# A change to a kernel

A Trainium2 kernel in Tile. Each change is traced through the code before it is run; then its result is given, and at the end why.

## The inputs

From the reference program:

~~~python
kernel_name = 'mk_gnn_resnorm_d2_gnn_r8_6564ee'
_drawn_inputs = setup_inputs
def setup_inputs(seed: int=0):
    np.random.seed(seed)
    _w = jnp.asarray
    def _rec_inputs():
        import jax
        import jax.numpy as jnp
        _gk = jax.random.key(seed)
        x = -0.000202 + 1 * jax.random.normal(jax.random.fold_in(_gk, 1), (12500, 256), jnp.float32)
        src = jax.random.randint(jax.random.fold_in(_gk, 2), (200000,), 0, 12500, jnp.int32)
        dst = jax.random.randint(jax.random.fold_in(_gk, 3), (200000,), 0, 12500, jnp.int32)
        _o = jnp.argsort(dst, stable=True)
        src = src[_o]
        dst = dst[_o]
        return (x, src, dst)
    x, src, dst = _rec_inputs()
    def _L0_gnn_setup():
        import jax, jax.numpy as jnp
        import numpy as np
        N_NODES = 3125
        N_EDGES = 50000
        D = 256
        key = jax.random.key(seed)
        k1, k2, k3, k4, k5 = jax.random.split(key, 5)
        feat = jax.random.normal(k1, (N_NODES, D), dtype=jnp.float32)
        src = jax.random.randint(k2, (N_EDGES,), 0, N_NODES, dtype=jnp.int32)
        dst = jax.random.randint(k3, (N_EDGES,), 0, N_NODES, dtype=jnp.int32)
        a = float(np.sqrt(6.0 / (D + D)))
        W1 = jax.random.uniform(k4, (D, D), minval=-a, maxval=a, dtype=jnp.float32)
        W2 = jax.random.uniform(k5, (D, D), minval=-a, maxval=a, dtype=jnp.float32)
        b = jnp.zeros((D,), dtype=jnp.float32)
        return {'feat': feat, 'W1': W1, 'W2': W2, 'b': b, 'src': src, 'dst': dst}
    _L0_gnn_all = _L0_gnn_setup()
    _L0_gnn_in = {k: v for k, v in _L0_gnn_all.items() if k in ('W1', 'W2', 'b')}
    del _L0_gnn_all
    def _L1_gnn_setup():
        import jax, jax.numpy as jnp
        import numpy as np
        N_NODES = 12500
        N_EDGES = 200000
        IN_DIM = 256
        OUT_DIM = 256
        key = jax.random.key(seed)
        k1, k2, k3 = jax.random.split(key, 3)
        x = jax.random.normal(k1, (N_NODES, IN_DIM), dtype=jnp.float32)
        limit = 0.1 * np.sqrt(6.0 / (IN_DIM + OUT_DIM))
        W = jax.random.uniform(k2, (OUT_DIM, IN_DIM), dtype=jnp.float32, minval=-limit, maxval=limit)
        b = jnp.zeros((OUT_DIM,), dtype=jnp.float32)
        edge_index = jax.random.randint(k3, (2, N_EDGES), 0, N_NODES, dtype=jnp.int64)
        return {'x': x, 'W': W, 'b': b, 'edge_index': edge_index}
    _L1_gnn_all = _L1_gnn_setup()
    _L1_gnn_in = {k: v for k, v in _L1_gnn_all.items() if k in ('W', 'b')}
    del _L1_gnn_all
    return {'x': x, 'src': src, 'dst': dst, 'L0_gnn_W1': _L0_gnn_in['W1'], 'L0_gnn_W2': _L0_gnn_in['W2'], 'L0_gnn_b': _L0_gnn_in['b'], 'L1_gnn_W': _L1_gnn_in['W'], 'L1_gnn_b': _L1_gnn_in['b']}
def setup_inputs(seed=0):
    import zlib
    import numpy as np
    out = dict(_drawn_inputs(seed))
    spreads = {'L0_gnn_b': (0.0, 0.8), 'L1_gnn_b': (0.0, 0.1)}
    factors = {'L0_gnn_W2': 3.893}
    for name, (base, spread) in spreads.items():
        noise = np.random.default_rng([zlib.crc32(name.encode()), seed]).standard_normal(out[name].shape)
        drawn = base * np.exp(spread * noise) if base else spread * noise
        out[name] = jnp.asarray(drawn.astype(out[name].dtype))
    for name, factor in factors.items():
        out[name] = (out[name] * factor).astype(out[name].dtype)
    return out
~~~

## The kernel

This version passes the check below. Parts that the changes do not touch are left out, as marked.

~~~python
import math
from contextlib import ExitStack
import numpy as np
import concourse.bass as bass
import concourse.tile as tile
from concourse import mybir
from concourse._compat import with_exitstack
from concourse.masks import make_identity
F32 = mybir.dt.float32
F16 = mybir.dt.float16
I32 = mybir.dt.int32
ALU = mybir.AluOpType
AF = mybir.ActivationFunctionType
AX = mybir.AxisListType
PS = bass.MemoryType.PSUM
DR = bass.MemoryType.DRAM
N = 12500
E = 200000
D = 256
P = 128
NT = (N + P - 1) // P
NPAD = NT * P
NCH = (E + P - 1) // P
NQ = (NCH + P - 1) // P
LOSC = 2048.0
BIG = 3.6e9
# ... lines 27 to 33 stand in the diff
KS = 68
GB = 4
PB = 4
PC = 18
PCAP = PC * P
NG = 25
NS = 32 * NT
def rows_of(t):
    return min(P, N - t * P)
# ... lines 43 to 79 left out
def gnn_kernel(ctx, tc, x, src, dst, W1, W2, b0, W, b1, c_base, c_iota, c_tri, c_triu, c_ej, c_off, c_low, c_pid, out):
    nc = tc.nc
    V, A, T_, G_ = nc.vector, nc.scalar, nc.tensor, nc.gpsimd
    cp = ctx.enter_context(tc.tile_pool(name="const", bufs=1))
    dp = ctx.enter_context(tc.tile_pool(name="dram", bufs=1, space=DR))
    tab1 = dp.tile([N, 2 * D], F16, name="tab1")
    tab2 = dp.tile([N, 2 * D], F16, name="tab2")
    x1d = dp.tile([N, D], F32, name="x1d")
    ident = cp.tile([P, P], F32, name="ident")
    make_identity(nc, ident)
    ident16 = cp.tile([P, P], F16, name="ident16")
    V.tensor_copy(ident16, ident)
    iota16 = cp.tile([P, 512], F16, name="iota16")
    triu16 = cp.tile([P, P], F16, name="triu16")
    triu = cp.tile([P, P], F32, name="triu")
    ej = cp.tile([P, 4, NG], F16, name="ej")
    low = cp.tile([P, PC, PC], F16, name="low")
    iota1 = cp.tile([P, P], F16, name="iota1")
    iotab = cp.tile([P, NT], F16, name="iotab")
    off = cp.tile([P, PB, PC], F32, name="off")
    base = cp.tile([P, 1], F32, name="base")
    pid1 = cp.tile([P, 1], F32, name="pid1")
    ones = cp.tile([P, 1], F32, name="ones")
    V.memset(ones, 1.0)
    ones16 = cp.tile([P, 1], F16, name="ones16")
    V.memset(ones16, 1.0)
    nc.scalar.dma_start(base, c_base)
    nc.scalar.dma_start(pid1, c_pid)
    nc.scalar.dma_start(triu, c_triu)
    V.tensor_scalar(pid1, pid1, 1.0, None, op0=ALU.add)
    V.tensor_copy(triu16, triu)
    nc.scalar.dma_start(off, c_off.rearrange("p (a b) -> p a b", a=PB))
    w1s = cp.tile([P, 2, D], F32, name="w1s")
    nc.scalar.dma_start(w1s, W1.rearrange("(k p) n -> p k n", p=P))
    w2s = cp.tile([P, 2, D], F32, name="w2s")
    nc.scalar.dma_start(w2s, W2.rearrange("(k p) n -> p k n", p=P))
    wts = cp.tile([P, 2, D], F32, name="wts")
    b0s = cp.tile([P, D], F32, name="b0s")
    nc.scalar.dma_start(b0s, b0[None, :].to_broadcast([P, D]))
    b1s = cp.tile([P, D], F32, name="b1s")
    nc.scalar.dma_start(b1s, b1[None, :].to_broadcast([P, D]))
    NSEG = NP1 // SEG
    NPE = NT - NP2
# ... lines 123 to 131 left out
    r2k = cp.tile([P, NT], F32, name="r2k")
    rlo = cp.tile([P, NT], F32, name="rlo")
    mask = cp.tile([P, NT], F32, name="mask")
    deg = cp.tile([P, NT], F32, name="deg")
    V.memset(deg, 0.0)
    rdeg = cp.tile([P, NT], F32, name="rdeg")
    bfac = cp.tile([P, NT], F32, name="bfac")
    eps = cp.tile([P, 1], F32, name="eps")
    V.memset(eps, 1e-5)
    mxs = cp.tile([P, NT], F32, name="mxs")
    V.memset(mxs, 0.0)
    bad = cp.tile([1, 1], I32, name="bad")
    TG = 7
    Tt = [cp.tile([P, min(TG, NT - t0), 2 * D], F16, name=f"T{t0}") for t0 in range(0, NT, TG)]
    V.memset(Tt[-1][64:], 0.0)
    def trow(b):
        return Tt[b // TG][:, b % TG]
    def pairs(ap, g, h):
        return ap[:, :, None, :].to_broadcast([P, g, h, 2])
    def iot(ap, g, h):
# ... lines 152 to 162 stand in the diff
        V.tensor_scalar(iotab, iota[:, :NT], 512.0, None, op0=ALU.subtract)
        V.tensor_scalar(iota1, iota[:, :P], 1.0, None, op0=ALU.add)
        ejf = p1.tile([P, 4 * NG], F32, name="ejf")
        nc.scalar.dma_start(ejf, c_ej)
        G_.tensor_copy(ej.rearrange("p a b -> p (a b)"), ejf)
        lowf = p1.tile([P, PC * PC], F32, name="lowf")
        nc.scalar.dma_start(lowf, c_low)
        G_.tensor_copy(low.rearrange("p a b -> p (a b)"), lowf)
        wl = p1.tile([P, 2, D], F32, name="wl")
# ... lines 172 to 187 left out
        V.tensor_tensor(out=halves(cmp)[:ECH], in0=pairs(dsf, ns, NT // 2)[:ECH], in1=iot(iota16[:, :NT], ns, NT // 2)[:ECH],
                        op=ALU.is_lt)
        cps = hp.tile([1, NT], F32, name="cps")
        for i in range(ns):
            T_.matmul(cps, ones16[:ECH], cmp[:ECH, i], start=(i == 0), stop=(i == ns - 1))
        sf = p1.tile([1, NT], F32, name="sf")
        V.tensor_scalar(sf, cps, float(SMP), float(SMP), op0=ALU.mult, op1=ALU.subtract)
        V.tensor_scalar(sf, sf, 0.0, None, op0=ALU.max)
# ... lines 196 to 201 stand in the diff
            full = min(P, E // P - q * P)
            sl = p0.tile([P, P], I32, name="sl")
            if full < nr:
                V.memset(sl[:nr], 0)
                tail = E - (q * P + full) * P
                nc.sync.dma_start(sl[full:nr, :tail], src[E - tail:][None, :])
# ... lines 208 to 221 left out
            for g0 in range(0, nr, 16):
                g = min(16, nr - g0)
                ohh = ohp.tile([P, 16, NT], F16, name="ohh")
                ohl = ohp.tile([P, 16, P], F16, name="ohl")
                V.tensor_tensor(out=halves(ohh[:, :g]), in0=iot(iota16[:, :NT], g, NT // 2),
                                in1=pairs(hl[:, 0, g0:g0 + g], g, NT // 2), op=ALU.is_equal)
                V.tensor_tensor(out=halves(ohl[:, :g]), in0=iot(iota16[:, :P], g, 64),
                                in1=pairs(hl[:, 1, g0:g0 + g], g, 64), op=ALU.is_equal)
                for i in range(g):
# ... lines 231 to 266 stand in the diff
        mv = np_.tile([P, 2], F32, name="mv")
        V.bn_aggr(mv[:R], st[:R])
        rs = np_.tile([P, 1], F32, name="rs")
        A.activation(rs[:R], mv[:R, 1:2], AF.Sqrt, bias=eps[:R])
        V.reciprocal(rs[:R], rs[:R])
        return mv, rs
    def node1(np_, zps, ops, xt, rS, mk, R):
        z1 = np_.tile([P, D], F32, name="z1")
# ... lines 275 to 283 stand in the diff
            T_.matmul(ops_[:R], zT[:, 2 + h, :R], w2s[:, h], start=False, stop=(h == 1))
# ... lines 285 to 296 stand in the diff
        return z, mv, rs
# ... lines 298 to 310 stand in the diff
        return o
    with tc.tile_pool(name="gath", bufs=4) as gp, tc.tile_pool(name="mp", bufs=11) as mp, \
# ... lines 313 to 324 stand in the diff
            c = slice(t, t + 1)
            xt = np_.tile([P, D], F32, name="xt", tag="xt")
            nc.sync.dma_start(xt[:R], x[t * P:t * P + R])
            V.tensor_scalar(mask[:R, c], deg[:R, c], 0.5, None, op0=ALU.is_gt)
            sl = np_.tile([P, D], F32, name="slo", tag="e")
# ... lines 330 to 336 stand in the diff
            A.copy(row[:R, 0], x1t[:R])
            d = np_.tile([P, D], F32, name="dif", tag="z1")
            V.tensor_tensor(out=d[:R], in0=x1t[:R], in1=row[:R, 0], op=ALU.subtract)
            A.activation(row[:R, 1], d[:R], AF.Copy, scale=LOSC)
            nc.sync.dma_start(x1d[t * P:t * P + R], x1t[:R])
            nc.sync.dma_start(tab2[t * P:t * P + R], row[:R].rearrange("p a d -> p (a d)"))
        def fn2(t, S):
            R = rows_of(t)
            c = slice(t, t + 1)
            x1t = np_.tile([P, D], F32, name="x1l", tag="xt")
            nc.sync.dma_start(x1t[:R], x1d[t * P:t * P + R])
            V.tensor_scalar(rdeg[:R, c], deg[:R, c], 1.0, None, op0=ALU.add)
            V.reciprocal(rdeg[:R, c], rdeg[:R, c])
            V.tensor_tensor(out=bfac[:R, c], in0=rdeg[:R, c], in1=deg[:R, c], op=ALU.mult)
            sl = np_.tile([P, D], F32, name="slo2", tag="e")
# ... lines 352 to 358 stand in the diff
            if not chain:
# ... lines 360 to 365 stand in the diff
            dl = o1.tile([P, P], I32, name="sdl_")
            nc.sync.dma_start(sl[:KS], src[bass.ds(rv, KS * P)].rearrange("(c e) -> c e", e=P))
            chain.append(nc.sync.dma_start(dl[:KS], dst[bass.ds(rv, KS * P)].rearrange("(c e) -> c e", e=P)))
            sf = o1.tile([P, P], F32, name="ssf")
            A.copy(sf[:KS], sl[:KS])
            df = o1.tile([P, P], F16, name="sdf")
            V.tensor_scalar(df[:KS], dl[:KS], base[:KS], float(s * SEG * P), op0=ALU.subtract, op1=ALU.subtract)
            ps = tps.tile([P, P], F32, name="pt", tag="pt")
            T_.transpose(ps[:, :KS], sf[:KS], ident[:KS, :KS])
            V.tensor_copy(srcI[:, s * KS:(s + 1) * KS], ps[:, :KS])
            pd = tps.tile([P, P], F16, name="pd", tag="pt")
            T_.transpose(pd[:, :KS], df[:KS], ident16[:KS, :KS])
            V.tensor_copy(drelP[:, s * KS:(s + 1) * KS], pd[:, :KS, None].to_broadcast([P, KS, 2]))
        def pool_stream(lay, nseg):
# ... lines 380 to 386 stand in the diff
                wb = 32 * max(WIN[k][1] - WIN[k][0] + 1 for k in range(k0, k0 + GB))
                m = mp.tile([P, GB, MW], F16, name="M")
                V.tensor_tensor(out=halves(m[:, :, :wb]), in0=iot(iota16[:, :wb], GB, wb // 2),
                                in1=pairs(drelP[:, c0:c0 + GB], GB, wb // 2), op=ALU.is_equal)
                M[s, b] = m
                rt = gp.tile([P, GB, 2 * D], F16, name="rowt")
                Rw[s, b] = rt
                for i in range(GB):
                    G_.indirect_dma_start(out=rt[:, i], out_offset=None, in_=tab[:, :],
                                          in_offset=bass.IndirectOffsetOnAxis(ap=srcI[:, c0 + i:c0 + i + 1], axis=0),
                                          bounds_check=N - 1, oob_is_err=False)
            def degs(s, i):
                t = s * SEG + i
                dg = tps.tile([P, 1], F32, name="dg", tag="pt")
                for blk in range(4 * i, 4 * i + 4):
                    for k in range(FIRST[blk], LAST[blk] + 1):
                        o = 32 * (blk - WIN[k][0])
                        T_.matmul(dg[32 * (blk % 4):32 * (blk % 4) + 32], M[s, k // GB][:, k % GB, o:o + 32], ones16,
                                  start=(k == FIRST[blk]), stop=(k == LAST[blk]))
                V.tensor_copy(deg[:, t:t + 1], dg)
            def back(s, b):
                for i in range(GB):
                    k = b * GB + i
                    for blk in range(WIN[k][0], WIN[k][1] + 1):
                        t, j = s * SEG + blk // 4, blk % 4
                        if t not in S:
                            S[t] = sp.tile([P, 2 * D], F32, name="S")
                        o = 32 * (blk - WIN[k][0])
                        T_.matmul(S[t][32 * j:32 * j + 32], M[s, b][:, i, o:o + 32], Rw[s, b][:, i],
                                  start=(k == FIRST[blk]), stop=(k == LAST[blk]))
            items = [(s, b) for s in range(nseg) for b in range(NB)]
            tile_last = [max(LAST[4 * i + j] for j in range(4)) // GB for i in range(SEG)]
            LA = 4
            for n in range(len(items) + LA):
                if n < len(items):
                    s, b = items[n]
                    if lay == 0 and b == 0:
                        L.append(lambda s=s: seg_prep(s))
                    L.append(lambda s=s, b=b: front(s, b))
                    if lay == 0:
                        for i in range(SEG):
                            if tile_last[i] == b:
                                L.append(lambda s=s, i=i: degs(s, i))
                if n >= LA:
                    s, b = items[n - LA]
# ... lines 432 to 438 stand in the diff
        prep = {}
        def pe_load(pb):
            n = bsize(pb)
            sI = o2.tile([P, PB, PC], I32, name="psI")
            dI = o2.tile([P, PB, PC], I32, name="pdI")
# ... lines 444 to 452 left out
        def pe_prep(pb):
            t0 = NP2 + pb * PB
# ... lines 455 to 476 left out
            code = o2.tile([P, PB, PC], F32, name="pcode")
            V.scalar_tensor_tensor(code, q["s"], 1024.0, dl, op0=ALU.mult, op1=ALU.add)
            V.scalar_tensor_tensor(code, code, 1.0, off, op0=ALU.add, op1=ALU.add)
            V.tensor_tensor(out=code, in0=code, in1=v, op=ALU.mult)
            rk = o2.tile([P, PB, PC], F32, name="prk")
# ... lines 482 to 488 stand in the diff
                            op=ALU.is_equal)
            pf = tps.tile([P, NT], F32, name="pf", tag="pt")
            for c in range(PC):
                T_.matmul(pf, triu16, oh[:, c, :NT], start=(c == 0), stop=(c == PC - 1))
# ... lines 493 to 499 stand in the diff
            V.tensor_tensor(out=eq, in0=eq, in1=low, op=ALU.mult)
# ... lines 501 to 511 stand in the diff
            V.tensor_tensor(out=halves(ohr), in0=iot(iota16[:, :32], PC, 16), in1=pairs(rP, PC, 16), op=ALU.is_equal)
# ... lines 513 to 524 stand in the diff
            A.copy(dslP[:, n], dd[:, :, None].to_broadcast([P, NG, 2]))
        def pe_ovf(pb):
            q = prep[pb]
            sc = o1.tile([P, PB, PC], F32, name="psc")
            V.scalar_tensor_tensor(sc, q["rk"], 31.5, q["code"], op0=ALU.is_gt, op1=ALU.mult)
            m8 = o1.tile([P, 8], F32, name="pm8")
            V.max(out=m8, in_=sc.rearrange("p a b -> p (a b)"))
            pr = o1.tile([P, 8], F32, name="ppr")
            cn = o1.tile([P, 1], F32, name="pcn")
            V.tensor_scalar(pr, m8, 0.5, None, op0=ALU.is_gt)
            V.tensor_reduce(cn, pr, axis=AX.X, op=ALU.add)
            po = tps.tile([P, 1], F32, name="po", tag="pt")
            T_.matmul(po, triu, cn, start=True, stop=True)
            sb = o1.tile([P, 1], F32, name="psb")
            V.tensor_copy(sb, po)
            KO = 4
            oo = o1.tile([P, KO, P], F32, name="poo")
            for k in range(KO):
                V.tensor_scalar(oo[:, k], iota16[:, :P], sb, float(k), op0=ALU.subtract, op1=ALU.is_equal)
            pc = tps.tile([P, 1], F32, name="pc", tag="pt")
            for k in range(KO):
                T_.matmul(pc, oo[:, k], m8[:, k:k + 1], start=(k == 0), stop=(k == KO - 1))
            ci = o1.tile([P, 1], I32, name="pci")
            V.tensor_scalar(ci, pc, 1.0, None, op0=ALU.subtract)
            cm = o1.tile([P, 1], I32, name="pcm")
            V.tensor_scalar(cm, pc, 1.0, 0.0, op0=ALU.subtract, op1=ALU.max)
            V.tensor_single_scalar(ovS[:, pb:pb + 1], cm, 10, op=ALU.logical_shift_right)
            V.tensor_single_scalar(cm, ci, 1023, op=ALU.bitwise_and)
            V.tensor_copy(ovD[:, pb], cm.to_broadcast([P, 2]))
            prep.pop(pb)
        ov = {}
        def ov_gather(lay, pb):
            g = o1.tile([P, 2 * D], F16, name="ovg")
            G_.indirect_dma_start(out=g, out_offset=None, in_=(tab1 if lay == 0 else tab2)[:, :],
                                  in_offset=bass.IndirectOffsetOnAxis(ap=ovS[:, pb:pb + 1], axis=0),
                                  bounds_check=N - 1, oob_is_err=False)
            m = o1.tile([P, 1, PB * P], F16, name="ovm")
            V.tensor_tensor(out=halves(m), in0=iot(iota16, 1, PB * P // 2), in1=pairs(ovD[:, pb:pb + 1], 1, PB * P // 2),
                            op=ALU.is_equal)
            ov[pb] = (g, m)
        ex = {}
        HG = ((0, 13), (13, NG))
        def expand(n, h):
            g0, g1 = HG[h]
            s0, s1 = P * g0, min(P * g1, NS)
            bc = o2.tile([P, 13 * P], F16, name="bc", bufs=3)
            nc.sync.dma_start(bc[:, :s1 - s0], ssl[n].rearrange("b r -> (b r)")[s0:s1][None, :].to_broadcast([P, s1 - s0]))
            V.tensor_scalar(bc[:, :s1 - s0], bc[:, :s1 - s0], pid1, None, op0=ALU.is_equal)
            od = o2.tile([P, 13, P], F16, name="od", bufs=2)
# ... lines 574 to 577 left out
        def pe_deg(n, h):
            pb, i = divmod(n, PB)
            t = NP2 + n
            bc, od = ex[n, h]
            g0, g1 = HG[h]
            if h == 0:
                dgp[n] = tps.tile([P, 2], F32, name="dg2", tag="pt")
            for g in range(g0, g1):
                K = min(P, (NT - 4 * g) * 32)
                T_.matmul(dgp[n][:, h:h + 1], od[:K, g - g0], ones16[:K], start=(g == g0), stop=(g == g1 - 1 and h == 0))
            if h == 1:
                T_.matmul(dgp[n][:, 1:2], ov[pb][1][:, 0, i * P:(i + 1) * P], ones16, start=False, stop=True)
                V.tensor_reduce(deg[:, t:t + 1], dgp.pop(n), axis=AX.X, op=ALU.add)
        cur = {}
        def group(n, g, ei):
            h = int(g >= HG[1][0])
            bc, od = ex[n, h]
            g0 = HG[h][0]
            K = min(P, (NT - 4 * g) * 32)
            gp_ = gps.tile([P, 2 * D], F32, name="Gp")
            for j in range(4):
                b = 4 * g + j
                if b < NT:
                    T_.matmul(gp_[32 * j:32 * j + 32], bc[:, 32 * b - P * g0:32 * b - P * g0 + 32], trow(b), start=True, stop=True)
            gs = gsb.tile([P, 2 * D], F16, name="Gs")
            if ei:
                V.tensor_copy(gs[:K], gp_[:K])
            else:
                A.copy(gs[:K], gp_[:K])
            if g == 0:
                cur[n] = spe.tile([P, 2 * D], F32, name="Spe")
            T_.matmul(cur[n], od[:K, g - g0], gs[:K], start=(g == 0), stop=False)
        def finish(lay, n):
            pb, i = divmod(n, PB)
# ... lines 612 to 641 stand in the diff
            tot = sum(map(len, streams))
            for _ in range(tot):
                c = min((k for k in range(len(streams)) if pos[k] < len(streams[k])),
                        key=lambda k: (pos[k] + 0.5) / len(streams[k]))
                out_.append(streams[c][pos[c]])
                pos[c] += 1
            return out_
        def flags():
# ... lines 650 to 659 left out
            T_.matmul(fp, ones, fs, start=True, stop=True)
            f2 = o1.tile([1, 2], F32, name="f2")
            V.tensor_scalar(f2[:, 0:1], fp[:, 0:1], P * NT - 0.5, None, op0=ALU.is_lt)
# ... lines 663 to 669 stand in the diff
            g = min(TG, NT - t0)
            gf = g if t0 + g < NT else g - 1
# ... lines 672 to 681 stand in the diff
    rd = dp.tile([N, 1], F32, name="rd")
    flag = nc.values_load(bad[0:1, 0:1], min_val=0, max_val=1)
    NF = NT - 1
    with tc.If(flag > 0):
        with tc.tile_pool(name="f", bufs=1) as f, tc.tile_pool(name="fz", bufs=1, space=PS) as fz, \
                tc.tile_pool(name="fo", bufs=1, space=PS) as fo, tc.tile_pool(name="fq", bufs=1, space=PS) as fq:
# ... lines 688 to 698 left out
            def prep(o, R):
                xt = f.tile([P, D], F32, name="fx")
# ... lines 701 to 712 left out
            def edges():
                with tc.For_i(0, E, ECH) as o:
# ... lines 715 to 724 left out
                    A = f.tile([P, P], F32, name="fA")
# ... lines 726 to 751 left out
            def fin1(o, R):
                xt = f.tile([P, D], F32, name="fx")
# ... lines 754 to 756 left out
                S = f.tile([P, C], F32, name="fS")
                nc.sync.dma_start(S[:R], sl(acc, o, R))
                mk = f.tile([P, 1], F32, name="fmk")
# ... lines 760 to 766 stand in the diff
                nc.sync.dma_start(sl(ytab, o, R), y[:R])
            def fin2(o, R):
                xt = f.tile([P, C], F32, name="fx2")
                nc.sync.dma_start(xt[:R], sl(ytab, o, R))
                S = f.tile([P, C], F32, name="fS")
                nc.sync.dma_start(S[:R], sl(acc, o, R))
                g1 = f.tile([P, 1], F32, name="fg1")
                nc.vector.tensor_scalar(g1[:R], S[:R, D:], 1.0, None, op0=ALU.add)
# ... lines 775 to 781 stand in the diff
            each_tile(fin1)
            each_tile(clear)
            edges()
            each_tile(fin2)
_INS = ["x", "src", "dst", "L0_gnn_W1", "L0_gnn_W2", "L0_gnn_b", "L1_gnn_W", "L1_gnn_b"]
_OUTS = [((N, D), "float32")]
def kernel(**inputs):
# ... lines 789 to 798 left out
    for name, a in arrays.items():
        args.append(nc.dram_tensor(name, a.shape, _mybir.dt.from_np(a.dtype), kind="ExternalInput").ap())
    for i, (shape, dtype) in enumerate(_OUTS):
        dt = _mybir.dt.from_np(np.dtype(dtype))
        args.append(nc.dram_tensor(f"out_{i}_dram", shape, dt, kind="ExternalOutput").ap())
# ... lines 804 to 808 left out
~~~

## The check

Each version is built for the chip and then run in the instruction-level simulator with its race detector on. The run must end, and the outputs must be finite and agree with the reference within bounds. A version can fail by a data race, a semaphore race, a deadlock, NaN or inf, wrong values, a read of memory that it has not written, or a refusal by the build. The simulator fills memory that was never written with NaN and refuses most reads of bytes that still belong to an earlier tile. Tile gives a tile its slot at its first write; tiles of one tag take their slots in the order in which the code first writes them, while other ready work may be reordered; a deadlock over slots is found when the kernel is built. The race detector takes semaphore waits and drains, with what follows from them, as order. Queue order serves between TensorE's matmuls and transposes, except in the row-tile case below; on another engine it does not order a compute instruction's write after an earlier compute instruction's read, whatever the distance. It also counts as data races, when nothing orders them, two engines on one PSUM bank and 32-partition quadrant, reads included; two matmuls from different row tiles of one tiling mode into one bank and quadrant; and two Pool instructions in which different Q7 cores both read or both write the same 16 partitions, the cores being counted from each operand's start partition. A wait on an engine's compute instruction covers its earlier compute instructions. Most reads of SBUF or PSUM bytes last written under another tensor's name are refused, padding included.

## Change 1, to the kernel above

~~~diff
--- before.py
+++ after.py
@@ -27,7 +27,13 @@
 ECH = 125
 SMP = 32
 DBG = {}
+XB = 6
 SEG = 4
+NPIECE = 8
+NBUILD = 11
+LEAD = 5
+DV1 = 0.35
+DV2 = 0.45
 ZSIG = 5.0
 NP1 = 56
 NP2 = 48
@@ -152,11 +158,28 @@
         return ap.rearrange("p (h t) -> p h t", t=2)[:, None].to_broadcast([P, g, h, 2])
     def halves(ap):
         return ap.rearrange("p c (h t) -> p c h t", t=2)
-    with tc.tile_pool(name="p0", bufs=2) as p0, \
-            tc.tile_pool(name="p1", bufs=1) as p1, \
-            tc.tile_pool(name="oh", bufs=3) as ohp, \
-            tc.tile_pool(name="p0ps", bufs=2, space=PS) as pp, \
-            tc.tile_pool(name="hps", bufs=1, space=PS) as hp:
+    xs = ExitStack()
+    xload = xs.enter_context(tc.tile_pool(name="xload", bufs=XB))
+    sqp = xs.enter_context(tc.tile_pool(name="sqp", bufs=1))
+    sqj = sqp.tile([P, D], F16, name="sqj")
+    xg = {}
+    def load_x(t0):
+        g = min(TG, NT - t0)
+        xt = xload.tile([P, TG, D], F32, name="xg")
+        gf = g if t0 + g < NT else g - 1
+        nc.scalar.dma_start(xt[:, :gf], x[t0 * P:(t0 + gf) * P].rearrange("(g p) d -> p g d", p=P))
+        if gf < g:
+            nc.scalar.dma_start(xt[:N - (NT - 1) * P, gf], x[(NT - 1) * P:N])
+        xg[t0] = xt
+    def square_x(t0):
+        for i in range(min(TG, NT - t0)):
+            t = t0 + i
+            R = rows_of(t)
+            A.activation(sqj[:R], xg[t0][:R, i], AF.Square, accum_out=mxs[:R, t:t + 1])
+    xgroups = list(range(0, NT, TG))
+    with tc.tile_pool(name="p1", bufs=1) as p1, \
+            tc.tile_pool(name="pps", bufs=2, space=PS) as pp, \
+            tc.tile_pool(name="cps", bufs=1, space=PS) as hp:
         iota = p1.tile([P, 512], F32, name="iota")
         nc.sync.dma_start(iota, c_iota)
         V.tensor_copy(iota16, iota)
@@ -196,6 +219,12 @@
         V.tensor_scalar(starts[:, :NT], sf, float(E - PCAP), None, op0=ALU.min)
         V.tensor_scalar(starts[:, NT:], sf[:, :NP1].rearrange("p (a b) -> p a b", b=SEG)[:, :, 0], float(E - KS * P), None,
                         op0=ALU.min)
+    with tc.tile_pool(name="p0", bufs=2) as p0, \
+            tc.tile_pool(name="oh", bufs=3) as ohp, \
+            tc.tile_pool(name="p0ps", bufs=2, space=PS) as pp, \
+            tc.tile_pool(name="hps", bufs=1, space=PS) as hp:
+        for t0 in xgroups[:XB]:
+            load_x(t0)
         hist = hp.tile([P, NT], F32, name="hist")
         for q in range(NQ):
             nr = min(P, NCH - q * P)
@@ -231,36 +260,46 @@
                     k = q * P + g0 + i
                     ne = min(P, E - k * P)
                     T_.matmul(hist, ohl[:ne, i], ohh[:ne, i], start=(k == 0), stop=(k == NCH - 1))
+            if q < XB:
+                square_x(xgroups[q])
         V.tensor_scalar(r, hist, 1.0, None, op0=ALU.max)
         A.activation(r, r, AF.Sqrt)
         V.reciprocal(r, r)
         V.tensor_scalar(r2k, r, LOSC, None, op0=ALU.mult)
         V.tensor_scalar(rlo, r, 1.0 / LOSC, None, op0=ALU.mult)
-    with tc.tile_pool(name="tb", bufs=4) as tb, tc.tile_pool(name="xload", bufs=3) as xload:
-        for t0 in range(0, NT, TG):
-            g = min(TG, NT - t0)
-            xt = xload.tile([P, TG, D], F32, name="xg")
-            gf = g if t0 + g < NT else g - 1
-            nc.sync.dma_start(xt[:, :gf], x[t0 * P:(t0 + gf) * P].rearrange("(g p) d -> p g d", p=P))
-            if gf < g:
-                nc.sync.dma_start(xt[:N - (NT - 1) * P, gf], x[(NT - 1) * P:N])
-            for i in range(g):
+    with tc.tile_pool(name="tb", bufs=4) as tb:
+        for t0 in xgroups:
+            late = t0 not in xg
+            if late:
+                load_x(t0)
+            for i in range(min(TG, NT - t0)):
                 t = t0 + i
                 R = rows_of(t)
-                sq = tb.tile([P, D], F16, name="sq")
-                A.activation(sq[:R], xt[:R, i], AF.Square, accum_out=mxs[:R, t:t + 1])
+                xt = xg[t0][:, i]
                 row = trow(t)
-                A.activation(row[:R, :D], xt[:R, i], AF.Copy, scale=r[:R, t:t + 1])
+                A.activation(row[:R, :D], xt[:R], AF.Copy, scale=r[:R, t:t + 1])
                 y2 = tb.tile([P, D], F32, name="y2")
-                G_.tensor_scalar(y2[:R], xt[:R, i], r2k[:R, t:t + 1], None, op0=ALU.mult)
+                if t % 2:
+                    A.activation(y2[:R], xt[:R], AF.Copy, scale=r2k[:R, t:t + 1])
+                else:
+                    V.tensor_scalar(y2[:R], xt[:R], r2k[:R, t:t + 1], None, op0=ALU.mult)
                 V.scalar_tensor_tensor(row[:R, D:], row[:R, :D], -LOSC, y2[:R], op0=ALU.mult, op1=ALU.add)
-                nc.scalar.dma_start(tab1[t * P:t * P + R], row[:R])
+                nc.sync.dma_start(tab1[t * P:t * P + R], row[:R])
+            if late:
+                square_x(t0)
+    xs.close()
     def transposes(pool, dstt, srcs, R):
-        ps = pool.tile([P, len(srcs) * 2, P], F32, name="zTp", tag="zTp")
+        ps = pool.tile([P, len(srcs) * 2, P], F32, name="zTp", tag="zm")
         for j, s in enumerate(srcs):
             for h in range(2):
                 T_.transpose(ps[:, 2 * j + h, :R], s[:R, h * P:(h + 1) * P], ident[:R, :R])
         A.copy(dstt[:, :, :R], ps[:, :, :R])
+    def drain(gen):
+        try:
+            while True:
+                next(gen)
+        except StopIteration as s_:
+            return s_.value
     def ln_stats(np_, z, R):
         st = np_.tile([P, 6], F32, name="st")
         V.bn_stats(st[:R], z[:R])
@@ -275,9 +314,11 @@
         V.tensor_tensor(out=z1[:R], in0=xt[:R], in1=rS[:R], op=ALU.add)
         z2 = np_.tile([P, D], F32, name="z2")
         V.tensor_tensor(out=z2[:R], in0=xt[:R], in1=rS[:R], op=ALU.mult)
+        yield
         zT = np_.tile([P, 4, P], F32, name="zT", tag="zT")
         transposes(zps, zT, [z1, z2], R)
-        ops_ = ops.tile([P, D], F32, name="mm", tag="mm")
+        yield
+        ops_ = ops.tile([P, D], F32, name="mm", tag="zm")
         for h in range(2):
             T_.matmul(ops_[:R], zT[:, h, :R], w1s[:, h], start=(h == 0), stop=False)
         for h in range(2):
@@ -285,12 +326,14 @@
         e = np_.tile([P, D], F32, name="e", tag="e")
         V.scalar_tensor_tensor(e[:R], ops_[:R], mk, b0s[:R], op0=ALU.mult, op1=ALU.add)
         V.scalar_tensor_tensor(e[:R], e[:R], 0.01, e[:R], op0=ALU.mult, op1=ALU.max)
+        yield
         sq = np_.tile([P, D], F16, name="sqe")
         ss = np_.tile([P, 1], F32, name="ss")
         A.activation(sq[:R], e[:R], AF.Square, accum_out=ss[:R])
         A.activation(ss[:R], ss[:R], AF.Sqrt)
         V.tensor_scalar(ss[:R], ss[:R], 1e-12, None, op0=ALU.max)
         V.reciprocal(ss[:R], ss[:R])
+        yield
         z = np_.tile([P, D], F32, name="z", tag="z")
         V.scalar_tensor_tensor(z[:R], e[:R], ss[:R], xt[:R], op0=ALU.mult, op1=ALU.add)
         mv, rs = ln_stats(np_, z, R)
@@ -298,13 +341,16 @@
     def node2(np_, zps, ops, x1t, S2, rd, bf, R):
         zT = np_.tile([P, 2, P], F32, name="zT2", tag="zT")
         transposes(zps, zT, [S2], R)
-        mm = ops.tile([P, D], F32, name="mm", tag="mm")
+        yield
+        mm = ops.tile([P, D], F32, name="mm", tag="zm")
         for h in range(2):
             T_.matmul(mm[:R], zT[:, h, :R], wts[:, h], start=(h == 0), stop=(h == 1))
+        yield
         u = np_.tile([P, D], F32, name="u", tag="z1")
         V.scalar_tensor_tensor(u[:R], b1s[:R], bf, x1t[:R], op0=ALU.mult, op1=ALU.add)
         z = np_.tile([P, D], F32, name="zz", tag="z")
         V.scalar_tensor_tensor(z[:R], mm[:R], rd, u[:R], op0=ALU.mult, op1=ALU.add)
+        yield
         mv, rs = ln_stats(np_, z, R)
         o = np_.tile([P, D], F32, name="o", tag="z2")
         V.tensor_scalar(o[:R], z[:R], mv[:R, 0:1], rs[:R], op0=ALU.subtract, op1=ALU.mult)
@@ -313,12 +359,11 @@
             tc.tile_pool(name="node", bufs=2) as np_, \
             tc.tile_pool(name="one", bufs=1) as o1, \
             tc.tile_pool(name="two", bufs=2) as o2, \
-            tc.tile_pool(name="gsb", bufs=2) as gsb, \
+            tc.tile_pool(name="gsb", bufs=3) as gsb, \
             tc.tile_pool(name="sps", bufs=2, space=PS) as sp, \
             tc.tile_pool(name="spe", bufs=1, space=PS) as spe, \
-            tc.tile_pool(name="gps", bufs=2, space=PS) as gps, \
+            tc.tile_pool(name="gps", bufs=3, space=PS) as gps, \
             tc.tile_pool(name="zps", bufs=1, space=PS) as zps, \
-            tc.tile_pool(name="ops", bufs=1, space=PS) as ops, \
             tc.tile_pool(name="tps", bufs=1, space=PS) as tps:
         def fn1(t, S):
             R = rows_of(t)
@@ -330,7 +375,9 @@
             A.activation(sl[:R], S[:R, D:], AF.Copy, scale=rlo[:R, c])
             rS = np_.tile([P, D], F32, name="rS", tag="z")
             V.scalar_tensor_tensor(rS[:R], S[:R, :D], r[:R, c], sl[:R], op0=ALU.mult, op1=ALU.add)
-            z, mv, rs = node1(np_, zps, ops, xt, rS, mask[:R, c], R)
+            yield
+            z, mv, rs = yield from node1(np_, zps, zps, xt, rS, mask[:R, c], R)
+            yield
             x1t = np_.tile([P, D], F32, name="x1t", tag="z2")
             V.tensor_scalar(x1t[:R], z[:R], mv[:R, 0:1], rs[:R], op0=ALU.subtract, op1=ALU.mult)
             row = np_.tile([P, 2, D], F16, name="row2")
@@ -352,7 +399,8 @@
             A.activation(sl[:R], S[:R, D:], AF.Copy, scale=1.0 / LOSC)
             S2 = np_.tile([P, D], F32, name="S2", tag="z")
             V.tensor_tensor(out=S2[:R], in0=S[:R, :D], in1=sl[:R], op=ALU.add)
-            o = node2(np_, zps, ops, x1t, S2, rdeg[:R, c], bfac[:R, c], R)
+            yield
+            o = yield from node2(np_, zps, zps, x1t, S2, rdeg[:R, c], bfac[:R, c], R)
             nc.sync.dma_start(out[t * P:t * P + R], o[:R])
         chain = []
         def start_reg(i, top):
@@ -360,6 +408,14 @@
                 return nc.sync.value_load(starts[0:1, i:i + 1], min_val=0, max_val=top)
             with tc.issue_after(chain[-1].ins):
                 return nc.sync.value_load(starts[0:1, i:i + 1], min_val=0, max_val=top)
+        gens = {}
+        def step(t):
+            g = gens.get(t)
+            if g is not None and next(g, 0) == 0:
+                gens.pop(t)
+        def begin(t, g):
+            gens[t] = g
+            step(t)
         def seg_prep(s):
             rv = start_reg(NT + s, E - KS * P)
             sl = o1.tile([P, P], I32, name="ssl_")
@@ -380,7 +436,7 @@
             tab = tab1 if lay == 0 else tab2
             fn = fn1 if lay == 0 else fn2
             NB = KS // GB
-            M, Rw, S, L = {}, {}, {}, []
+            M, Rw, S, L, pend = {}, {}, {}, [], []
             def front(s, b):
                 k0 = b * GB
                 c0 = s * KS + k0
@@ -432,7 +488,12 @@
                     L.append(lambda s=s, b=b: back(s, b))
                     for i in range(SEG):
                         if tile_last[i] == b:
-                            L.append(lambda s=s, i=i: fn(s * SEG + i, S.pop(s * SEG + i)))
+                            L.append(lambda t=s * SEG + i: begin(t, fn(t, S.pop(t))))
+                            pend += [t_ for t_ in [s * SEG + i] for _ in range(NPIECE)]
+                    if pend:
+                        t = pend.pop(0)
+                        L.append(lambda t=t: step(t))
+            L.extend(lambda t=t: step(t) for t in pend)
             return L
         def bsize(pb):
             return min(PB, NPE - pb * PB)
@@ -482,7 +543,7 @@
             if n < PB:
                 V.memset(rk, 0.0)
             q.update(b=bP, b16=b16, l=lP, dp=dP, code=code, rk=rk)
-        def pe_rank(pb, i):
+        def pe_build(pb, i):
             q = prep[pb]
             oh = o1.tile([P, PC, NT], F16, name="pohb")
             V.tensor_tensor(out=halves(oh[:, :, :NT]), in0=iot(iotab, PC, NT // 2), in1=pairs(q["b"][:, i], PC, NT // 2),
@@ -493,7 +554,10 @@
             rs = o1.tile([P, PC], F32, name="prs")
             jk = o1.tile([P, NT], F16, name="pjk")
             for c in range(PC):
+                if c % 3 == 0:
+                    yield
                 V.scalar_tensor_tensor(jk, pf, 1.0, oh[:, c, :NT], op0=ALU.mult, op1=ALU.mult, accum_out=rs[:, c:c + 1])
+            yield
             eq = o1.tile([P, PC, PC], F16, name="peq")
             V.tensor_tensor(out=halves(eq), in0=iot(q["b16"][:, i], PC, PC // 2), in1=pairs(q["b"][:, i], PC, PC // 2),
                             op=ALU.is_equal)
@@ -501,11 +565,8 @@
             wr = o1.tile([P, PC], F32, name="pwr")
             V.tensor_reduce(wr, eq, axis=AX.X, op=ALU.add)
             V.tensor_tensor(out=q["rk"][:, i], in0=wr, in1=rs, op=ALU.add)
-            q["oh"] = oh
-        def pe_slots(pb, i):
-            q = prep[pb]
+            yield
             n = pb * PB + i
-            oh = q["oh"]
             rP = o1.tile([P, PC, 2], F16, name="prP")
             V.tensor_copy(rP, q["rk"][:, i, :, None].to_broadcast([P, PC, 2]))
             ohr = o1.tile([P, PC, 32], F16, name="pohr")
@@ -513,12 +574,14 @@
             rh = o1.tile([P, PC, 64], F16, name="prh")
             V.tensor_tensor(out=halves(rh[:, :, :32]), in0=halves(ohr), in1=pairs(q["l"][:, i], PC, 16), op=ALU.mult)
             V.tensor_tensor(out=halves(rh[:, :, 32:]), in0=halves(ohr), in1=pairs(q["dp"][:, i], PC, 16), op=ALU.mult)
+            yield
             sd = tps.tile([P, 64], F32, name="sd", tag="pt")
             for c in range(PC):
                 T_.matmul(sd[:NT], oh[:, c, :NT], rh[:, c], start=(c == 0), stop=(c == PC - 1))
             s16 = o2.tile([P, 64], F16, name="ps16")
             A.copy(s16[:NT], sd[:NT])
             nc.sync.dma_start(ssl[n], s16[:NT, :32])
+            yield
             dd = tps.tile([P, NG], F32, name="dd", tag="pt")
             for j in range(4):
                 T_.matmul(dd[32 * j:32 * j + 32], s16[:NT, 32:], ej[:NT, j], start=True, stop=True)
@@ -612,30 +675,49 @@
             g, m = ov[pb]
             S = cur.pop(n)
             T_.matmul(S, m[:, 0, i * P:(i + 1) * P], g, start=False, stop=True)
-            (fn1 if lay == 0 else fn2)(NP2 + n, S)
+            begin(NP2 + n, (fn1 if lay == 0 else fn2)(NP2 + n, S))
+        builds = {}
+        def bstep(n):
+            g = builds.get(n)
+            if g is None:
+                g = builds[n] = pe_build(*divmod(n, PB))
+            next(g, None)
         def pe_stream(lay, order, build, dvf):
-            fronts, groups = [], []
+            todo = []
             for n in order:
-                pb, i = divmod(n, PB)
-                f = []
                 if n in build:
+                    pb, i = divmod(n, PB)
+                    f = []
                     if i == 0:
                         f += [lambda pb=pb: pe_load(pb), lambda pb=pb: pe_prep(pb)]
-                        for ii in range(bsize(pb)):
-                            f += [lambda pb=pb, ii=ii: pe_rank(pb, ii), lambda pb=pb, ii=ii: pe_slots(pb, ii)]
-                        f += [lambda pb=pb: pe_ovf(pb)]
-                if i == 0:
-                    f.append(lambda pb=pb: ov_gather(lay, pb))
+                    f += [lambda n=n: bstep(n)] * NBUILD
+                    if i == bsize(pb) - 1:
+                        f.append(lambda pb=pb: pe_ovf(pb))
+                    todo.append(f)
+                else:
+                    todo.append([])
+            L = []
+            first_build = min((k for k, f in enumerate(todo) if f), default=len(order))
+            for k in range(first_build, min(first_build + (LEAD if first_build == 0 else 0), len(order))):
+                L += todo[k]
+            def front(k):
+                if k >= len(order):
+                    return []
+                n = order[k]
+                pb, i = divmod(n, PB)
+                f = [lambda pb=pb: ov_gather(lay, pb)] if i == 0 else []
                 for h in range(2):
                     f.append(lambda n=n, h=h: expand(n, h))
                     if lay == 0:
                         f.append(lambda n=n, h=h: pe_deg(n, h))
-                fronts.append(f)
-                groups.append([lambda n=n, g=g: group(n, g, int((g + 1) * dvf) > int(g * dvf)) for g in range(NG)]
-                              + [lambda n=n: finish(lay, n)])
-            L = list(fronts[0])
-            for k, gr in enumerate(groups):
-                L += merge([gr, fronts[k + 1] if k + 1 < len(fronts) else []])
+                return f
+            L += front(0)
+            for k, n in enumerate(order):
+                gr = [lambda n=n, g=g: group(n, g, int((g + 1) * dvf) > int(g * dvf)) for g in range(NG)]
+                bl = todo[k + LEAD] if k + LEAD < len(order) else []
+                nd = [lambda t=NP2 + order[k - 1]: step(t)] * NPIECE if k else []
+                L += merge([gr, front(k + 1), bl, nd]) + [lambda n=n: finish(lay, n)]
+            L += [lambda t=NP2 + order[-1]: step(t)] * NPIECE
             return L
         def merge(streams):
             out_, pos = [], [0] * len(streams)
@@ -663,7 +745,7 @@
             V.tensor_scalar(f2[:, 1:2], fp[:, 1:2], float(E), None, op0=ALU.not_equal)
             V.tensor_tensor(out=bad, in0=f2[:, 0:1], in1=f2[:, 1:2], op=ALU.max)
         n1 = NP1 - NP2
-        for f in merge([pe_stream(0, list(range(n1, NPE)), set(range(n1, NPE)), 0.0), pool_stream(0, NP1 // SEG)]):
+        for f in merge([pe_stream(0, list(range(n1, NPE)), set(range(n1, NPE)), DV1), pool_stream(0, NP1 // SEG)]):
             f()
         flags()
         for ti, t0 in enumerate(range(0, NT, TG)):
@@ -672,10 +754,10 @@
             nc.sync.dma_start(Tt[ti][:, :gf], tab2[t0 * P:(t0 + gf) * P].rearrange("(g p) d -> p g d", p=P))
             if gf < g:
                 nc.sync.dma_start(Tt[ti][:N - (NT - 1) * P, gf], tab2[(NT - 1) * P:N])
-        for f in merge([pe_stream(1, list(range(n1, NPE)) + list(range(n1)), set(range(n1)), 0.3), pool_stream(1, NP2 // SEG)]):
+        for f in merge([pe_stream(1, list(range(n1, NPE)) + list(range(n1)), set(range(n1)), DV2), pool_stream(1, NP2 // SEG)]):
             f()
-    general_path(tc, nc, dp, cp, bad, x, src, dst, r, ident, c_tri, b0s, b1s, node1, node2, out)
-def general_path(tc, nc, dp, cp, bad, x, src, dst, r, ident, c_tri, b0s, b1s, node1, node2, out):
+    general_path(tc, nc, dp, cp, bad, x, src, dst, r, ident, c_tri, b0s, b1s, node1, node2, drain, out)
+def general_path(tc, nc, dp, cp, bad, x, src, dst, r, ident, c_tri, b0s, b1s, node1, node2, drain, out):
     C = D + 1
     ytab = dp.tile([N, C], F32, name="ytab")
     acc = dp.tile([N, C], F32, name="acc")
@@ -760,7 +842,7 @@
                 nc.vector.tensor_scalar(mk[:R], S[:R, D:], 0.5, None, op0=ALU.is_gt)
                 rS = f.tile([P, D], F32, name="frS")
                 nc.vector.tensor_scalar(rS[:R], S[:R, :D], rc[:R], None, op0=ALU.mult)
-                z, mv, rs = node1(f, fz, fo, xt, rS, mk[:R], R)
+                z, mv, rs = drain(node1(f, fz, fo, xt, rS, mk[:R], R))
                 y = f.tile([P, C], F32, name="fy")
                 nc.vector.memset(y, 1.0)
                 nc.vector.tensor_scalar(y[:R, :D], z[:R], mv[:R, 0:1], rs[:R], op0=ALU.subtract, op1=ALU.mult)
@@ -775,7 +857,7 @@
                 nc.vector.reciprocal(g1[:R], g1[:R])
                 g2 = f.tile([P, 1], F32, name="fg2")
                 nc.vector.tensor_tensor(out=g2[:R], in0=g1[:R], in1=S[:R, D:], op=ALU.mult)
-                o_ = node2(f, fz, fo, xt[:, :D], S, g1[:R], g2[:R], R)
+                o_ = drain(node2(f, fz, fo, xt[:, :D], S, g1[:R], g2[:R], R))
                 nc.sync.dma_start(sl(out, o, R), o_[:R])
             each_tile(prep)
             edges()
~~~

### Trace

**1. The diff, in order.**
- Constants XB=6, NPIECE=8, NBUILD=11, LEAD=5, DV1, DV2.
- `xload` and `sqp` open before the histogram block. `load_x` issues on the Activation queue, and `square_x` writes `mxs` through the junk tile `sqj`.
- The first block splits into `p1`/`pps`/`cps` and `p0`/`oh`/`p0ps`/`hps`.
- The table loop takes `xg[t0]`; `y2` moves from Pool to ScalarE/VectorE; the `tab1` store moves to SP.
- `zTp` and `mm` share tag "zm".
- `node1`, `node2`, `fn1`, `fn2` become generators.
- `gsb` and `gps` go to 3 buffers; pool `ops` disappears.
- `gens`/`step`/`begin` are added; `pool_stream` gains `pend`.
- `pe_rank` and `pe_slots` become the generator `pe_build`; `pe_stream` is rebuilt.
- `general_path` wraps the nodes in `drain`.

**2. Early x loads.** There are 98 tiles in groups of 7, so 14 groups. Groups 0 to 5 load before the histogram. NCH = 1563 and NQ = 13, so `if q < XB: square_x(xgroups[q])` runs for q = 0..5 and squares all six. Group 6 (t0 = 42) is not in `xg`, so `late` loads it into the slot of group 0, whose readers were all written earlier. It is squared after its rows. The last group writes only 84 rows of its last tile, and every reader uses `[:R]` with R = 84. `mxs` is preset to 0. This place is sound.

**3. Operands of `y2`.** `A.activation(..., AF.Copy, scale=r2k[:R, t:t + 1])` has a [P,1] fp32 scale, and `V.tensor_scalar` has a [P,1] scalar. Both are legal in SBUF, and `r2k` is written before the loop.

**4. PSUM banks.** The main block has sps 2, spe 1, gps 3, zps 1, tps 1, which is 8 banks. `zTp` is 4·128·4 = 2048 bytes, one bank, and `mm` is 1 KiB in the same slot. Could the single "zm" slot lock? `zTp` is written and copied out inside one piece, and `mm` is written and read by `e` inside the next piece. No "zm" tile stays live over a yield, so that tag alone does not lock.

**5. Pieces of `pe_build`.** c = 0,3,…,15 gives 6 yields, and four more follow: after `jk`, after the rank, after `rh`, after `ssl`. That is 10 yields, so 11 calls finish it, equal to NBUILD. `pf` (tag "pt", one buffer) stays live over yields, so later "pt" tiles wait for it. Its readers, the `jk` instructions, need only `pf` and `oh`, so they can proceed. `dg2` stays live from h = 0 to h = 1; its closing matmuls need `od` and `ov`, which earlier work supplies.

**6. Pieces of `fn1`.** `begin` runs piece 0: `xt`, `slo` (tag e), `rS` (tag z).
- Step 1 writes `z1` (tag z1) and `z2` (tag z2).
- Step 2 writes `zT`.
- Step 3 writes `mm` and `e`.
- Step 4 writes `ss`.
- Step 5 writes `z` (tag z) and the statistics.
- Step 6 writes `x1t` (tag z2), `row2`, `dif` (tag z1) and the stores.

Six steps suffice, so of the 8 queued the last two do nothing. The pool is `tc.tile_pool(name="node", bufs=2)`, so every tag has two slots.

**7. Can `pend` keep up?** Each finished tile does `pend += ... range(NPIECE)`, which is 8 entries. Each item does one `t = pend.pop(0)`. A segment has NB = 68/4 = 17 items and 4 tiles, so 32 entries enter while 17 leave. The queue grows, over 14 segments 448 against 238. Tiles therefore begin while earlier ones are unfinished. The question is whether two slots per tag allow that.

**8. First tiles by hand.** A segment is 512 nodes at mean degree 16, about 2048 edges per tile, and one batch is 512 edges. The lines that make LAST are not shown. With a margin of a few hundred edges `tile_last` is about 4, 8, 12, 16, and the capacity of 17 batches bounds the last. By item:
- 4: begin T0, T0 step 1. Items 5 to 7: T0 steps 2 to 4.
- 8: begin T1, T0 step 5. 9: T0 step 6. 10, 11: empty.
- 12: begin T2, T1 step 1. 13 to 15: T1 steps 2 to 4.
- 16: begin T3, then T1 step 5. 17: T1 step 6. 18, 19: empty.
- 20: T2 step 1. 28: T3 step 1.

The `begin` lambda is appended before the popped step, so begin T3 precedes T1 step 5.

**9. Tag z in that order.** The writes are rS0, rS1, z0, rS2, rS3, z(T1). When z(T1) needs its slot, the two slots hold rS2 and rS3, for both had to be first written before it. One must be released. rS2 is read by `z1` and `z2` of T2 (item 20), rS3 by those of T3 (item 28).

Can `z1` of T2 run early? Tag z1 is written as z1(T0), dif(T0), z1(T1), dif(T1), z1(T2). So z1(T2) comes after `dif` of T1, which reads `x1t` of T1, which reads z(T1). The cycle is z(T1) → release of rS2 → z1(T2) → dif(T1) → x1t(T1) → z(T1). T3 is further back in the same tag. Reordering of ready work does not help, because the order inside a tag is fixed.

**10. Does the exact `tile_last` matter?** A shift by one item could move this first instance, but the surplus of 15 entries per segment keeps growing. Later, three or more tiles have begun with no step taken while an older tile still owes its `z`. rS of the third then needs `z1` of the first, which sits behind `dif` of the older tile in tag z1, and that `dif` needs a `z` placed behind the third rS. The same cycle forms. The PE stream's nodes draw on the same tags and add writers, not slots.

**11. Remaining places.** `fn2` owes 4 steps after `begin` and has the same queue of 8. `drain` runs a generator whole and returns its value, so `general_path` keeps its old order. `begin` and `finish` in the PE stream hold one node at a time, with 8 steps before the next `finish`. No other fault was found.

**12. Weighing.** Tables, banks and build pieces hold. The slot cycle in the "node" pool follows from counts alone, is independent of schedule, and is met while the kernel is built. The forecast is a deadlock over tile slots.

Verdict before the run: it deadlocks (chance of passing: 4 in 100).

### Result

The version deadlocked.

~~~text
DeadlockException: Deadlock detected!
Tile xt_4720 (needed by I-4721, InstDMACopy from kernel.py::372) is waiting for a slot of tag 'xt' (without tag= or offset=, a tile's tag is its name) of pool 'node' (bufs=2); all of that tag's slots are held by xt_4105, xt_4499.
Tile rS_4890 (needed by I-4891, InstTensorScalarPtr from kernel.py::377) is waiting for a slot of tag 'z' of pool 'node' (bufs=2); all of that tag's slots are held by rS_4504, rS_4725.
Tile bc_5793 (needed by I-5794, InstDMACopy from kernel.py::634) is waiting for a slot of tag 'bc' (without tag= or offset=, a tile's tag is its name) of pool 'two' (bufs=3); all of that tag's slots are held by bc_4810, bc_5107, bc_5452.
Tile Spe_5385 (needed by I-5386, InstMatmult from kernel.py::672) is waiting for a slot of tag 'Spe' (without tag= or offset=, a tile's tag is its name) of pool 'spe' (bufs=1); all of that tag's slots are held by Spe_4734.
Tile ssf_7917 (needed by I-7918, InstTensorCopy from kernel.py::426) is waiting for a slot of tag 'ssf' (without tag= or offset=, a tile's tag is its name) of pool 'one' (bufs=1); all of that tag's slots are held by ssf_6282.
Tile Gs_5475 (needed by I-5476, InstTensorCopy from kernel.py::669) is waiting for a slot of tag 'Gs' (without tag= or offset=, a tile's tag is its name) of pool 'gsb' (bufs=3); all of that tag's slots are held by Gs_5383, Gs_5422, Gs_5449.
Tile od_5455 (needed by I-5456, InstTensorTensor from kernel.py::637) is waiting for a slot of tag 'od' (without tag= or offset=, a tile's tag is its name) of pool 'two' (bufs=2); all of that tag's slots are held by od_4813, od_5110.
Tile Gp_5537 (needed by I-5538, InstMatmult from kernel.py::664) is waiting for a slot of tag 'Gp' (without tag= or offset=, a tile's tag is its name) of pool 'gps' (bufs=3); all of that tag's slots are held by Gp_5470, Gp_5486, Gp_5519.
[cut]
~~~

## Trying a fix

Steps 7 and 9 found it: `rS_4890` waits on tag 'z', held by `rS_4504` and `rS_4725`, while `xt_4720` waits behind `xt_4105` and `xt_4499`. The list is cut. Pool nodes must end before the next begins. Step 4 missed `mm` in `node2`, live over a yield.

~~~diff
--- before.py
+++ after.py
@@ -346,5 +346,4 @@
         for h in range(2):
             T_.matmul(mm[:R], zT[:, h, :R], wts[:, h], start=(h == 0), stop=(h == 1))
-        yield
         u = np_.tile([P, D], F32, name="u", tag="z1")
         V.scalar_tensor_tensor(u[:R], b1s[:R], bf, x1t[:R], op0=ALU.mult, op1=ALU.add)
@@ -489,6 +488,7 @@
                     for i in range(SEG):
                         if tile_last[i] == b:
+                            L.extend(lambda t=t: step(t) for t in pend)
                             L.append(lambda t=s * SEG + i: begin(t, fn(t, S.pop(t))))
-                            pend += [t_ for t_ in [s * SEG + i] for _ in range(NPIECE)]
+                            pend = [s * SEG + i] * NPIECE
                     if pend:
                         t = pend.pop(0)
~~~

The owed steps now precede each `begin`, so one pool node and one PE node are open at most, each with one live tile per "node" tag: two slots suffice. `mm` and its reader share a piece. `begin` keeps its place, so `S` is released as before. The risk left is the single "pt" slot, where `pf` and `dg2` live over other work, or a race that the deadlock hid. Passing is likelier than not. Chance of passing: 77 in 100.

The patched version passed the check.

The run confirms the two hunks together; neither was tested alone, so removing the `yield` in `node2` is not proven needed, and nothing ran on a chip. The patch cures the fault for the check. It gives up some spreading: owed Pool steps bunch before the next `begin`. "Pool nodes must end before the next begins" is too strong: enough slots for the overlapping nodes would also do.

## Why change 1 failed

The rule that decides is Tile's: tiles of one tag are first written in code order, so a write placed behind a newer tile's cannot be brought forward to free a slot. The kernel before was protected because `fn(s * SEG + i, ...)` ran a tile to its end in one call, so no Pool-stream node was open when the next began.

On a chip. The build stops while the instructions are being ordered, so no program exists and nothing reaches a chip.

The trace in hindsight. Step 9 decided it, with the queue count of step 7: 32 in, 17 out.

Step 9 is wrong on the holders: "the two slots hold rS2 and rS3". The message shows rS_4504 and rS_4725 holding, with rS_4890 still waiting. On a likely reading, from the spacing of the ids, these are T2, a PE node and T3. The step also leaves out tag "xt", where xt_4720 waits; on that reading it closes the loop.

Step 4 is false in "No "zm" tile stays live over a yield". In `node2` the matmuls write `mm`, a `yield` follows, and `z` reads `mm` afterwards. The patched version removes that `yield`.

Step 8 guessed `tile_last`, since the lines making LAST are left out; ids 4105, 4499 and 4890, some 390 apart, fit its four-item spacing.

To carry over. When a per-tile function is cut into queued pieces, count pieces queued against pieces taken per loop trip. Then list each tag's first writes across all streams sharing the pool, and, wherever an unfinished tile's next write stands behind a newer tile's, check that the slots these need come free without that write. Such an order is harmless while enough slots are free, as with one Pool node and one PE node in the patched version.
